# A change to a kernel

A Trainium2 kernel in raw Bass. Each change is traced through the code before it is run; then its result is given, and at the end why.

## The inputs

From the reference program:

~~~python
kernel_name = 'mk_cond_seq_d2_seqx_r2_87fb6e'
~~~

The reference program's inputs, by name, type and shape:

~~~text
x: float32 [8, 512, 512]
cond_2048: float32 [8, 1024]
mask_BxSx1_fk1: float32 [8, 512, 1]
mask_BxS_ik0: int32 [8, 512]
L0_cond_ln_w: float32 [512]
L0_cond_ln_b: float32 [512]
L0_cond_Wq: float32 [512, 512]
L0_cond_bq: float32 [512]
L0_cond_Wk: float32 [512, 512]
L0_cond_bk: float32 [512]
L0_cond_Wv: float32 [512, 512]
L0_cond_bv: float32 [512]
L0_cond_W_emb: float32 [1024, 1024]
L0_cond_b_emb: float32 [1024]
L0_cond_ln2_w: float32 [512]
L0_cond_ln2_b: float32 [512]
L0_cond_W_out: float32 [512, 512]
L0_cond_b_out: float32 [512]
L1_cond_norm_scale: float32 [512]
L1_cond_norm_bias: float32 [512]
L1_cond_Wq: float32 [512, 512]
L1_cond_bq: float32 [512]
L1_cond_Wk: float32 [512, 512]
L1_cond_bk: float32 [512]
L1_cond_Wv: float32 [512, 512]
L1_cond_bv: float32 [512]
L1_cond_film_emb_W: float32 [1024, 1024]
L1_cond_film_emb_b: float32 [1024]
L1_cond_film_norm_scale: float32 [512]
L1_cond_film_norm_bias: float32 [512]
L1_cond_film_out_W: float32 [512, 512]
L1_cond_film_out_b: float32 [512]
~~~

## The kernel

This version passes the check below. Parts that the changes do not touch are left out, as marked.

~~~python
from contextlib import ExitStack
import concourse.bass as bass
from concourse import mybir
P = 128
LAYERS = 2
B, S, D, E = 8, 512, 512, 1024
T = S // P
C = D // P
KE = E // P
UNITS = LAYERS * B
HEADS = (8, 16)
EPS = 1e-5
RING = 6
UP = 2.0**13
NORM_MAX = float(D) ** 0.5 * 1.001
ONE = 2.0**15
MASK_ADD = 1e6
MASKED_OUT = -3e38
EXP_BITS = 0x7F800000
TINY = 2.0**-38
F32 = mybir.dt.float32
F16 = mybir.dt.float16
I32 = mybir.dt.int32
ALU = mybir.AluOpType
ACT = mybir.ActivationFunctionType
AX_X = mybir.AxisListType.X
RMAX = bass.bass_isa.ReduceOp.max
LN_W, LN_B, B_K, LN2_W, LN2_B, B_EMB = 0, 4, 8, 12, 16, 20
COLS = 28
LN, V_BOUND = 7, 4
STAGES = [("K", 0), ("YT", -1), ("V", 0), ("Q", 0), ("XT", 1), ("O", -1), ("Y", 0)]
OFFSET = dict(STAGES)
SLOTS = [(name, i) for name, _ in STAGES for i in range(4)]
def order(u):
    if not isinstance(u, int):
        return SLOTS
    here = [(name, i) for name, i in SLOTS if 0 <= u + OFFSET[name] < UNITS]
    if u == UNITS - 1:
        y = here.index(("Y", 0))
        here = [n for n in here[:y] if n != ("O", 3)] + here[y:]
    if u == UNITS:
        here = [n for n in here if n[0] == "YT"] + [("O'", 3)]
    return here
def slot(name, i):
    return 3 if name == "O'" else slot("O", i) if name == "Y" else SLOTS.index((name, i)) % RING
# ... lines 46 to 55 left out
        before, n = order(now)[place]
        if slot(before, n) == slot(name, i):
            return before.rstrip("'"), n, now + OFFSET[before.rstrip("'")] - (before == "O'")
def build(nc, x_d, emb_d, mask0_d, mask1_d, w_d, bias_d, wemb_d, cols_d, ident_d, blocks_d, out_d):
    with ExitStack() as ctx:
        def sb(name, shape, dt):
            return ctx.enter_context(nc.sbuf_tensor("sb_" + name, shape, dt))
        def sem(name):
            return ctx.enter_context(nc.semaphore(name))
# ... lines 65 to 69 left out
        k_or_qt = sb("k_or_qt", [P, C, S], F32)
        kt_or_y = sb("kt_or_y", [P, T, D], F32)
        v_parts = sb("v_parts", [P, T, D], F32)
        v_or_q = sb("v_or_q", [P, T, D], F32)
        kq_hi = sb("kq_hi", [P, C * S], F16)
# ... lines 75 to 81 left out
        tanh = sb("tanh", [P, 2, S], F32)
# ... lines 83 to 112 left out
        q_max = sb("q_max", [P, T, max(HEADS)], F32)
        q_sum = sb("q_sum", [P, T, max(HEADS)], F32)
        q_recip = sb("q_recip", [P, T, max(HEADS)], F32)
        minus_half = sb("minus_half", [P, T], F32)
# ... lines 117 to 126 left out
        v_peak = sb("v_peak", [P, 1], F32)
        y_up = sb("y_up", [P, LAYERS], F32)
        spare = sb("spare", [P, 6], F32)
        ring = [ctx.enter_context(nc.psum_tensor(f"ring{i}", [P, 512], F32)) for i in range(RING)]
        att_ps = ctx.enter_context(nc.psum_tensor("att_ps", [P, C, P], F32))
        film_ps = ctx.enter_context(nc.psum_tensor("film_ps", [P, 512], F32))
        def bank(name, i):
            return ring[slot(name, i)][:]
        last_o = [att_ps[:].rearrange("p c n -> p (c n)"), film_ps[:], bank("O", 0), bank("O'", 3)]
        def flat16(buffer):
            return buffer[:].rearrange("p a b -> p (a b)").bitcast(F16)
        def parts(buffer):
            return flat16(buffer)[:, 0:T * D], flat16(buffer)[:, T * D:2 * T * D]
        def tile(buffer, a, b):
            return buffer[:, (4 * a + b) * P:(4 * a + b + 1) * P]
        kt_hi, kt_lo = parts(kt_or_y)
        qt_hi, qt_lo = parts(k_or_qt)
        v_hi, v_lo = (half.rearrange("p (t d) -> p t d", t=T) for half in parts(v_parts))
        k_lo, q_lo = parts(k_or_qt)[0], parts(v_or_q)[0]
        v = q = v_or_q
        def xu(b):
            return x[:, bass.ds(b * T, T), :] if not isinstance(b, int) else x[:, b * T:b * T + T, :]
        def xt(b, t):
            return x[:, bass.ds(b * T + t, 1), :].squeeze(1) if not isinstance(b, int) else x[:, b * T + t, :]
        def batch(unit, layer):
            return unit - layer * B
        last_ht_hi, last_ht_lo = xt_hi, xt_lo
        K_, V_, Q_, O_ = range(4)
        HELD = ((0, 1, 2, 3), (4, 0, 1, 2))
        w_stage2 = wemb.rearrange("p a b c -> p (a b c)").rearrange("p (c n) -> p c n", c=C)
        stages = ((w_stage, kt_or_y, v_parts, w_stage), (w_stage, w_stage2, w_stage, w_stage))
        wemb0 = x[:, 4 * T:8 * T, :].rearrange("p (k h) d -> p k (h d)", k=KE)
        x0_loaded = [sem(f"x0_loaded{t}") for t in range(T)]
        x1_loaded, x_loaded = sem("x1_loaded"), sem("x_loaded")
        emb_loaded = sem("emb_loaded")
        cols_loaded, ident_loaded, tables_loaded = sem("cols_loaded"), sem("ident_loaded"), sem("tables_loaded")
        row_bias_loaded = [sem(f"row_bias_loaded{i}") for i in range(LAYERS)]
# ... lines 164 to 175 left out
        FREES = {"K": k_masked, "YT": film_read, "V": v_biased, "Q": q_biased, "XT": xn_ready, "O": x_new, "Y": y_ready}
# ... lines 177 to 179 left out
        turn_allowed = sem("turn_allowed")
        k_hi_ready, k_lo_ready, q_hi_ready, q_lo_ready = sem("k_hi_ready"), sem("k_lo_ready"), sem("q_hi_ready"), sem("q_lo_ready")
        kt_hi_ready, kt_lo_ready, qt_hi_ready, qt_lo_ready = (
            sem("kt_hi_ready"), sem("kt_lo_ready"), sem("qt_hi_ready"), sem("qt_lo_ready"))
        v_hi_ready, v_lo_ready = sem("v_hi_ready"), sem("v_lo_ready")
        att_hi_ready, att_lo_ready = sem("att_hi_ready"), sem("att_lo_ready")
        k_top_ready, k_shift_ready, k_exp, k_recip_ready = sem("k_top_ready"), sem("k_shift_ready"), sem("k_exp"), sem("k_recip_ready")
        q_max_ready, q_centred, q_exp, q_summed, q_recip_ready = (
            sem("q_max_ready"), sem("q_centred"), sem("q_exp"), sem("q_summed"), sem("q_recip_ready"))
        x_stats_ready, x_mv_ready, x_var_ready, x_rstd_ready, x_affine_ready = (
# ... lines 190 to 205 left out
        def _(sp):
            def load_mask(layer, b):
                src = (mask0_d, mask1_d)[layer]
                row = src[b:b + 1, :] if isinstance(b, int) else src[bass.ds(b, 1), :]
                dst = mask_raw[:] if layer == 0 else mask_raw[:].bitcast(I32)
                sp.dma_start(dst, row.broadcast_to([P, S])).then_inc(mask_loaded, 16)
            def load_w(layer, m):
                if (layer, m) == (0, O_):
                    sp.wait_ge(w_ready[0], K_ + 1)
                elif (layer, m) == (1, K_):
                    sp.wait_ge(w_ready[0], O_ + 1)
                elif (layer, m) == (1, Q_):
                    sp.wait_ge(w_ready[1], K_ + 1)
                elif (layer, m) == (1, O_):
                    sp.wait_ge(w_ready[1], Q_ + 1)
                sp.dma_start(stages[layer][m][:], w_d[layer][m].rearrange("(c p) n -> p c n", p=P)).then_inc(w_loaded[m], 16)
            def load_row(dst, src, loaded):
                sp.dma_start(dst, src.rearrange("(a d) -> a d", a=1).broadcast_to([P, D])).then_inc(loaded, 16)
            def load_wemb0(begin, end):
                sp.dma_start(wemb0[:, :, begin:end], wemb_d[0].rearrange("(k p) n -> p k n", p=P)[:, :, begin:end]
                             ).then_inc(wemb0_loaded[begin > 0], 16)
            def load_wemb1(js):
                for j in js:
                    if j == 0:
                        sp.wait_ge(w_ready[1], V_ + 1)
                    if j >= 2:
                        sp.wait_ge(film_summed, 2 * C + j - 1)
                    sp.dma_start(wemb[:, j % 2], wemb_d[1].rearrange("(k p) n -> p k n", p=P)[:, :, j * P:j * P + P]
                                 ).then_inc(wemb_loaded[j % 2], 16)
            def turn(out, source, ready, value, turned):
                sp.wait_ge(ready, value)
                sp.sem_inc(turn_allowed, 1)
                sp.dma_start_transpose(out.rearrange("p (n m) -> p n m", m=P), source).then_inc(turned, 16)
            def step(u, back, following, film=False):
                if following is not None:
                    sp.wait_ge(k_normed, 4 * (u + 1))
# ... lines 242 to 244 left out
                else:
                    sp.wait_ge(w_ready[0], V_ + 1)
                if film:
                    load_wemb1((2, 3))
# ... lines 249 to 265 left out
            def store(b):
                dst = out_d[b] if isinstance(b, int) else out_d[bass.ds(b, 1)].squeeze(0)
                sp.dma_start(dst.rearrange("(t p) d -> p t d", p=P), xu(b)).then_inc(out_stored, 16)
            def load_x(b, loaded):
                sp.dma_start(xu(b), x_d[b].rearrange("(t p) d -> p t d", p=P)).then_inc(loaded, 16)
# ... lines 271 to 312 left out
        def _(pe):
            def take_bank(name, i, u):
                before = previous_user(name, i, u)
                if before is not None:
                    stage, n, unit = before
                    pe.wait_ge(FREES[stage], 4 * unit + n + 1)
                return bank(name, i)
            def product(out, pairs):
                for n, (lhs, rhs) in enumerate(pairs):
                    last = nc.tensor.matmul(out, lhs, rhs, start=(n == 0), stop=(n == len(pairs) - 1))
                return last
            def split_pairs(lhs_hi, lhs_lo, rhs_hi, rhs_lo):
                return [p for c in range(C) for p in ((lhs_hi(c), rhs_hi(c)), (lhs_hi(c), rhs_lo(c)), (lhs_lo(c), rhs_hi(c)))]
            def nothing(i):
                pass
            def project_features(name, u, m, layer, between=nothing):
                hi, lo = w_hi[HELD[layer][m]], w_lo[HELD[layer][m]]
                for i in range(C):
                    f = slice(i * P, i * P + P)
                    out = take_bank(name, i, u)
                    product(out, split_pairs(lambda c: hi[:, c, f], lambda c: lo[:, c, f],
                                             lambda c: xt_hi[:, c, :], lambda c: xt_lo[:, c, :])).then_inc(done[name], 1)
                    between(i)
            def project_tokens(name, u, m, layer, a_hi, a_lo, tiles=range(T), between=nothing):
                hi, lo = w_hi[HELD[layer][m]], w_lo[HELD[layer][m]]
                for i in tiles:
                    s = slice(i * P, i * P + P)
                    out = take_bank(name, i, u)
                    product(out, split_pairs(lambda c: a_hi[:, c, s], lambda c: a_lo[:, c, s],
                                             lambda c: hi[:, c, :], lambda c: lo[:, c, :])).then_inc(done[name.rstrip("'")], 1)
                    between(i)
            def turn(name, i, u, source):
                out = take_bank(name, i, u)
                for j in range(4):
                    last = nc.tensor.transpose(out[:, j * P:j * P + P], source(i, j), ident[:])
                last.then_inc(done[name], 1)
            def turn_x(u):
                for i in range(C):
                    if i == 0:
                        pe.wait_ge(xh_ready, 4 * (u + 2))
                    turn("XT", i, u, lambda c, t: xh_or_h[:, t, c * P:c * P + P])
# ... lines 354 to 368 left out
            def attend(u):
                pe.wait_ge(qt_hi_ready, 16 * (u + 1))
                pe.wait_ge(qt_lo_ready, 16 * (u + 1))
                pe.wait_ge(att_lo_ready, u + 1)
                for t in range(T):
                    out = take_bank("Y", t, u)
                    for c in range(C):
                        hi, lo = tile(qt_hi, t, c), tile(qt_lo, t, c)
                        last = product(out[:, c * P:c * P + P], [(hi, att_hi[:, c, :]), (hi, att_lo[:, c, :]), (lo, att_hi[:, c, :])])
                    last.then_inc(done["Y"], 1)
            def step(u, front, back, following, first=False):
                def film_after(n):
                    return (lambda i: sum_film(front, [n + i] if n + i < (4, 2 * C)[front] else [])) if first else nothing
# ... lines 382 to 389 left out
                if first:
                    pe.wait_ge(w_ready[front], V_ + 1)
                project_tokens("V", u, V_, front, xt_hi, xt_lo, between=film_after((2, 0)[front]))
                if first:
# ... lines 394 to 411 left out
                if back is not None:
                    pe.wait_ge(ht_lo_ready, 4 * u)
                    pe.wait_ge(w_ready[back], O_ + 1)
                    project_tokens("O", u, O_, back, ht_hi, ht_lo, range(T if following is not None else T - 1))
                attend(u)
# ... lines 417 to 456 left out
        def _(dve):
            links = [0]
            def link(ins):
                links[0] += 1
                ins.then_inc(dve_chain, 1)
                dve.wait_ge(dve_chain, links[0])
            def wait_here(semaphore, value, word):
                dve.wait_ge(semaphore, value)
                nc.vector.memset(spare[:, word:word + 1], 0.0)
            def power(layer, n):
                at = (slice(None), layer, slice(n, n + 1))
                link(nc.vector.tensor_scalar(scale_down[at].bitcast(I32), peak_all[at].bitcast(I32), EXP_BITS, None, ALU.bitwise_and))
                link(nc.vector.tensor_scalar(scale_up[at].bitcast(I32), scale_down[at].bitcast(I32), EXP_BITS, None, ALU.bitwise_xor))
            def find_peak(layer, m):
                dve.wait_ge(w_loaded[m], 16 * (layer + 1))
                at = peak[:, layer, m:m + 1]
                link(nc.vector.tensor_reduce(at, stages[layer][m][:].rearrange("p c n -> p (c n)"), AX_X, ALU.max,
                                             apply_absolute_value=True))
                nc.vector.tensor_scalar(at, at, TINY, None, ALU.max).then_inc(w_peak, 1)
            def find_scale(layer, m):
                dve.wait_ge(w_peak_all, 4 * layer + m + 1)
                power(layer, m)
                up, down = scale_up[:, layer, m:m + 1], scale_down[:, layer, m:m + 1]
                nc.vector.tensor_scalar(up, up, UP, None, ALU.mult).then_inc(w_scale_ready, 1)
                if m == O_:
                    link(nc.vector.tensor_scalar(down, down, 0.5 / UP, None, ALU.mult))
                else:
                    link(nc.vector.tensor_scalar(down, down, 0.5 / UP, scale_down[:, layer, LN:LN + 1], ALU.mult, ALU.mult))
                if layer == 0 and m == K_:
                    dve.wait_ge(w_scale_ready, 1)
                    link(nc.vector.tensor_scalar(mask_scale[:], up, scale_up[:, layer, LN:LN + 1], MASK_ADD, ALU.mult, ALU.mult))
            def v_scales(layer):
                bound = peak_all[:, layer, V_BOUND:V_BOUND + 1]
                link(nc.vector.tensor_reduce(bound, bias_v[layer][:], AX_X, ALU.max, apply_absolute_value=True))
                link(nc.vector.tensor_scalar(v_peak[:], peak_all[:, layer, V_:V_ + 1], float(D), peak_all[:, layer, LN:LN + 1],
                                             ALU.mult, ALU.mult))
                link(nc.vector.tensor_tensor(bound, bound, v_peak[:], ALU.add))
                power(layer, V_BOUND)
                up, down = scale_up[:, layer, V_BOUND:V_BOUND + 1], scale_down[:, layer, V_:V_ + 1]
                link(nc.vector.tensor_scalar(up, up, UP, None, ALU.mult))
                link(nc.vector.tensor_scalar(down, down, up, None, ALU.mult))
                link(nc.vector.tensor_scalar(y_up[:, layer:layer + 1], up, ONE, None, ALU.mult))
                link(nc.vector.tensor_scalar(bias_v[layer][:], bias_v[layer][:], up, None, ALU.mult))
            def split_low(m):
                for c in range(C):
                    dve.wait_ge(w_hi_ready, 4 * m + c + 1)
                    last = nc.vector.scalar_tensor_tensor(out=w_lo[m][:, c, :], in0=stages[0][m][:, c, :],
                                                          scalar=scale_up[:, 0, m:m + 1], in1=w_hi[m][:, c, :],
                                                          op0=ALU.mult, op1=ALU.subtract)
                last.then_inc(w_ready[0], 1)
            def ln_peaks(layer):
                for n, at in ((4, LN_W), (5, LN_B)):
                    link(nc.vector.tensor_reduce(peak[:, layer, n:n + 1], cols[:, layer, at:at + C], AX_X, ALU.max,
                                                 apply_absolute_value=True))
                at = peak[:, layer, LN:LN + 1]
                link(nc.vector.scalar_tensor_tensor(out=at, in0=peak[:, layer, 4:5], scalar=NORM_MAX,
                                                    in1=peak[:, layer, 5:6], op0=ALU.mult, op1=ALU.add))
                nc.vector.tensor_scalar(at, at, TINY, None, ALU.max).then_inc(ln_peak, 1)
            def ln_scales(layer):
                dve.wait_ge(ln_peak_all, layer + 1)
                power(layer, LN)
                up, down = scale_up[:, layer, LN:LN + 1], scale_down[:, layer, LN:LN + 1]
                link(nc.vector.tensor_scalar(up, up, UP, None, ALU.mult))
                link(nc.vector.tensor_scalar(down, down, 0.5 / UP, None, ALU.mult))
                nc.vector.tensor_scalar(ln_now[:, layer, 0, :], cols[:, layer, LN_W:LN_W + C], up, None, ALU.mult).then_inc(ln_ready, 1)
                nc.vector.tensor_scalar(ln_now[:, layer, 1, :], cols[:, layer, LN_B:LN_B + C], up, None, ALU.mult).then_inc(ln_ready, 1)
            def prepare_film(layer):
                wide = lambda at: cols[:, layer, at:at + C].unsqueeze(2).broadcast_to([P, C, B])
                dve.wait_ge(film_summed, 2 * C * (layer + 1))
                ins = nc.vector.tensor_tensor(film_f[:], film_ps[:, 0:2 * C * B].rearrange("p (j b) -> p j b", b=B),
                                              cols[:, layer, B_EMB:B_EMB + 2 * C].unsqueeze(2).broadcast_to([P, 2 * C, B]), ALU.add)
                ins.then_inc(film_ps_read, 1)
                dve.wait_ge(film_ps_read, layer + 1)
                link(nc.vector.tensor_scalar(film_f[:, 0:C, :], film_f[:, 0:C, :], 1.0, None, ALU.add))
                link(nc.vector.tensor_tensor(film_g[:], film_f[:, 0:C, :], wide(LN2_W), ALU.mult))
                link(nc.vector.tensor_tensor(film_s[:], film_f[:, 0:C, :], wide(LN2_B), ALU.mult))
                link(nc.vector.tensor_tensor(film_s[:], film_s[:], film_f[:, C:2 * C, :], ALU.add))
                link(nc.vector.tensor_reduce(peak[:, layer, 4:5], film_g[:].rearrange("p c b -> p (c b)"), AX_X, ALU.max,
                                             apply_absolute_value=True))
                link(nc.vector.tensor_reduce(peak[:, layer, 5:6], film_s[:].rearrange("p c b -> p (c b)"), AX_X, ALU.max,
                                             apply_absolute_value=True))
                link(nc.vector.scalar_tensor_tensor(out=peak[:, layer, 6:7], in0=peak[:, layer, 4:5], scalar=NORM_MAX,
                                                    in1=peak[:, layer, 5:6], op0=ALU.mult, op1=ALU.add))
                nc.vector.tensor_scalar(peak[:, layer, 6:7], peak[:, layer, 6:7], TINY, None, ALU.max).then_inc(film_peak, 1)
                dve.wait_ge(film_peak_all, layer + 1)
                power(layer, 6)
                link(nc.vector.tensor_scalar(scale_up[:, layer, 6:7], scale_up[:, layer, 6:7], UP, None, ALU.mult))
                link(nc.vector.tensor_scalar(scale_down[:, layer, 6:7], scale_down[:, layer, 6:7], 0.5 / UP, None, ALU.mult))
                table = lambda kind: film[layer][:, :, kind, :].rearrange("p b c -> p c b")
                up = scale_up[:, layer, 6:7]
                link(nc.vector.tensor_scalar(table(0), film_g[:], 0.5, None, ALU.mult))
                link(nc.vector.tensor_scalar(table(1), film_s[:], 0.5, None, ALU.mult))
                link(nc.vector.tensor_scalar(table(2), film_g[:], 0.5, up, ALU.mult, ALU.mult))
                link(nc.vector.tensor_scalar(table(3), film_s[:], 0.5, up, ALU.mult, ALU.mult))
                link(nc.vector.tensor_tensor(down_o[:, layer:layer + 1], scale_down[:, layer, O_:O_ + 1],
                                             scale_down[:, layer, 6:7], ALU.mult))
            def x_statistics(unit, layer):
                b = batch(unit, layer)
                if layer == 1:
                    dve.wait_ge(x_new, 4 * (b + 1))
                for t in range(T):
                    if isinstance(unit, int) and unit == 0:
                        dve.wait_ge(x0_loaded[t], 16)
                    nc.vector.bn_stats(x_stats[:, t, :], xt(b, t)).then_inc(x_stats_ready, 1)
                wait_here(x_stats_ready, 4 * (unit + 1), 4)
                for t in range(T):
                    nc.vector.bn_aggr(x_mean_var[:, t, :], x_stats[:, t, :]).then_inc(x_mv_ready, 1)
                dve.wait_ge(x_mv_ready, 4 * (unit + 1))
                nc.vector.tensor_scalar(x_var[:], x_mean_var[:, :, 1], EPS, None, ALU.add).then_inc(x_var_ready, 1)
            def x_affine(unit):
                dve.wait_ge(x_rstd_ready, unit + 1)
                nc.vector.scalar_tensor_tensor(out=x_add[:], in0=x_mean_var[:, :, 0], scalar=-1.0, in1=x_rstd[:],
                                               op0=ALU.mult, op1=ALU.mult).then_inc(x_affine_ready, 1)
            def step(u, front, back, following, prep=None):
                u_is_first = isinstance(u, int) and u == 0
                def residual(tiles, unit, banks=[bank("O", t) for t in range(T)]):
                    dve.wait_ge(x_biased, unit + 1)
                    b = batch(unit, back)
                    for t in tiles:
                        dve.wait_ge(done["O"], 4 * unit + t + 1)
                        nc.vector.scalar_tensor_tensor(out=xt(b, t), in0=banks[t], scalar=down_o[:, back:back + 1],
                                                       in1=xt(b, t), op0=ALU.mult, op1=ALU.add).then_inc(x_new, 1)
                if back is not None:
                    b = batch(u - 1, back)
                    src = film[back][:, b] if isinstance(b, int) else film[back][:, bass.ds(b, 1)].squeeze(1)
                    nc.vector.tensor_copy(film_now[:], src).then_inc(film_now_ready, 1)
                if prep == 1:
                    find_peak(1, K_)
                if front is not None:
                    heads = HEADS[front]
                    dve.wait_ge(mask_loaded, 16 * (u + 1))
                    if front == 0:
                        nc.vector.tensor_scalar(mask_add[:], mask_raw[:], 1.0, mask_scale[:], ALU.subtract, ALU.mult
                                                ).then_inc(mask_ready, 1)
                        nc.vector.tensor_scalar(mask_raw[:], mask_raw[:], ONE, None, ALU.mult).then_inc(mask_factor_ready, 1)
                    else:
                        mask_int = mask_raw[:].bitcast(I32)
# ... lines 594 to 606 left out
                    dve.wait_ge(k_masked, 4 * (u + 1))
                    nc.vector.tensor_tensor(k_top[:], k_max[:], bias_k, ALU.add).then_inc(k_top_ready, 1)
                    dve.wait_ge(k_top_ready, u + 1)
                    nc.vector.tensor_tensor(k_shift[:], bias_k, k_top[:], ALU.subtract).then_inc(k_shift_ready, 1)
                if following is not None:
                    x_statistics(u + 1, following)
# ... lines 613 to 627 left out
                def split_k():
                    for i in range(C):
                        dve.wait_ge(k_hi_ready, 4 * u + i + 1)
                        if i:
                            dve.wait_ge(k_lo_ready, 4 * u + i)
                        nc.vector.tensor_tensor(k_lo[:, i * S:i * S + S], k_or_qt[:, i, :], kq_hi[:, i * S:i * S + S], ALU.subtract
                                                ).then_inc(k_lo_ready, 1)
                if back is None:
                    split_k()
                if back is not None:
                    for c in range(C):
                        if c == 2 and front is not None:
                            split_k()
                        if front is None:
                            dve.wait_ge(film_read, 4 * (u - 1) + c + 1)
                            link(nc.vector.tensor_scalar(xh_or_h[:, c, :], bank("YT", c), film_now[:, 2, c:c + 1],
                                                         film_now[:, 3, c:c + 1], ALU.mult, ALU.add))
                            if c == 1:
                                residual((T - 1,), u - 2, {T - 1: bank("O'", T - 1)})
                        else:
                            dve.wait_ge(film_read, 4 * (u - 1) + c + 1)
                        nc.vector.scalar_tensor_tensor(out=xh_or_h[:, c, :], in0=tanh[:, c % 2, :], scalar=1.0,
                                                       in1=xh_or_h[:, c, :], op0=ALU.add, op1=ALU.mult).then_inc(h_ready, 1)
                    if front is None:
                        residual(range(T), u - 1, last_o)
                if u_is_first:
                    split_low(Q_)
                    ln_scales(1)
                if front is not None:
                    for t in range(T):
                        dve.wait_ge(done["V"], 4 * u + t + 1)
                        nc.vector.scalar_tensor_tensor(out=v[:, t, :], in0=bank("V", t), scalar=scale_down[:, front, V_:V_ + 1],
                                                       in1=bias_v[front][:], op0=ALU.mult, op1=ALU.add).then_inc(v_biased, 1)
                if u_is_first:
                    find_peak(0, O_)
                if following is not None:
                    x_affine(u + 1)
                if u_is_first:
                    find_scale(0, O_)
                if front is not None:
                    by_head = lambda a: a.rearrange("p (h e) -> p h e", h=heads)
                    wide = lambda a: a.unsqueeze(2).broadcast_to([P, heads, D // heads])
                    def sum_q(t):
                        dve.wait_ge(q_exp, 4 * u + t + 1)
                        nc.vector.tensor_reduce(q_sum[:, t, 0:heads], by_head(q[:, t, :]), AX_X, ALU.add).then_inc(q_summed, 1)
                    if prep == 2:
                        dve.wait_ge(bias_q1_loaded, 16)
                    for t in range(T):
                        dve.wait_ge(v_lo_ready, 4 * u + t + 1)
                        dve.wait_ge(done["Q"], 4 * u + t + 1)
                        nc.vector.scalar_tensor_tensor(out=q[:, t, :], in0=bank("Q", t), scalar=scale_down[:, front, Q_:Q_ + 1],
                                                       in1=bias_q[:], op0=ALU.mult, op1=ALU.add).then_inc(q_biased, 1)
                        dve.wait_ge(q_biased, 4 * u + t + 1)
                        nc.vector.tensor_reduce(q_max[:, t, 0:heads], by_head(q[:, t, :]), AX_X, ALU.max).then_inc(q_max_ready, 1)
                        dve.wait_ge(q_max_ready, 4 * u + t + 1)
                        nc.vector.tensor_tensor(by_head(q[:, t, :]), by_head(q[:, t, :]), wide(q_max[:, t, 0:heads]),
                                                ALU.subtract).then_inc(q_centred, 1)
                        if t:
                            sum_q(t - 1)
                if front is not None:
                    dve.wait_ge(att_summed, u + 1)
                    if front == 0:
                        for c in range(C):
                            last = nc.vector.scalar_tensor_tensor(out=att[:, c, :], in0=att_ps[:, c, :],
                                                                  scalar=k_recip[:, c:c + 1], in1=blocks[:, 0, :],
                                                                  op0=ALU.mult, op1=ALU.mult)
                    else:
                        last = nc.vector.tensor_tensor(att[:], att_ps[:], blocks[:, 1:2, :].broadcast_to([P, C, P]), ALU.mult)
                    last.then_inc(att_ready, 1)
                    sum_q(T - 1)
                    for t in range(T):
                        dve.wait_ge(q_hi_ready, 4 * u + t + 1)
                        if t:
                            dve.wait_ge(q_lo_ready, 4 * u + t)
                        nc.vector.scalar_tensor_tensor(out=q_lo[:, t * D:t * D + D], in0=q[:, t, :], scalar=ONE,
                                                       in1=kq_hi[:, t * D:t * D + D], op0=ALU.mult, op1=ALU.subtract
                                                       ).then_inc(q_lo_ready, 1)
                    dve.wait_ge(q_summed, 4 * (u + 1))
                    nc.vector.tensor_scalar(q_sum[:, :, 0:heads], q_sum[:, :, 0:heads], y_up[:, front:front + 1], None, ALU.mult
                                            ).then_inc(q_sum_scaled, 1)
                    dve.wait_ge(q_sum_scaled, u + 1)
                    nc.vector.reciprocal(q_recip[:, :, 0:heads], q_sum[:, :, 0:heads]).then_inc(q_recip_ready, 1)
                if prep:
                    find_peak(1, V_ if prep == 1 else O_)
                if back is not None and following is not None:
                    residual(range(2), u - 1)
                if prep:
                    find_scale(1, V_ if prep == 1 else O_)
                if prep == 1:
                    v_scales(1)
                if back is not None and following is not None:
                    residual((2, 3), u - 1)
                if front is not None and following is None:
                    residual(range(T - 1), u - 1)
                if front is not None:
                    dve.wait_ge(q_recip_ready, u + 1)
                    for t in range(T + 1):
                        if t < T:
                            dve.wait_ge(done["Y"], 4 * u + t + 1)
                            nc.vector.tensor_tensor(by_head(kt_or_y[:, t, :]), by_head(bank("Y", t)),
                                                    wide(q_recip[:, t, 0:heads]), ALU.mult).then_inc(y_ready, 1)
                        if t:
                            dve.wait_ge(y_ready, 4 * u + t)
                            nc.vector.bn_stats(y_stats[:, t - 1, :], kt_or_y[:, t - 1, :]).then_inc(y_stats_ready, 1)
                    wait_here(y_stats_ready, 4 * (u + 1), 5)
                    for t in range(T):
                        nc.vector.bn_aggr(y_mean_var[:, t, :], y_stats[:, t, :]).then_inc(y_mv_ready, 1)
                    dve.wait_ge(y_mv_ready, 4 * (u + 1))
                    nc.vector.tensor_scalar(y_var[:], y_mean_var[:, :, 1], EPS, None, ALU.add).then_inc(y_var_ready, 1)
                    dve.wait_ge(y_rstd_ready, u + 1)
                    nc.vector.scalar_tensor_tensor(out=y_add[:], in0=y_mean_var[:, :, 0], scalar=-1.0, in1=y_rstd[:],
                                                   op0=ALU.mult, op1=ALU.mult).then_inc(y_affine_ready, 1)
                if u_is_first:
                    prepare_film(0)
                    split_low(O_)
                if prep == 1:
                    find_peak(1, Q_)
                if prep == 2:
                    prepare_film(1)
            nc.vector.memset(minus_half[:], -0.5).then_inc(consts_ready, 1)
            x_statistics(0, 0)
            dve.wait_ge(cols_loaded, 16)
            ln_peaks(0)
            x_affine(0)
            ln_scales(0)
            dve.wait_ge(emb_loaded, 16)
            link(nc.vector.tensor_scalar(emb_half[:], emb[:], 0.5, None, ALU.mult))
            dve.wait_ge(emb_tanh_ready, 1)
            nc.vector.scalar_tensor_tensor(out=emb[:], in0=emb_tanh[:], scalar=1.0, in1=emb_half[:], op0=ALU.add, op1=ALU.mult
                                           ).then_inc(emb_ready, 1)
            find_peak(0, K_)
            dve.wait_ge(tables_loaded, 16)
            find_scale(0, K_)
            split_low(K_)
            find_peak(0, V_)
            for c in range(C):
                dve.wait_ge(xt_hi_ready, c + 1)
                nc.vector.tensor_tensor(xt_lo[:, c, :], xh_or_h[:, c, :], xt_hi[:, c, :], ALU.subtract).then_inc(xt_lo_ready, 1)
            find_scale(0, V_)
            find_peak(0, Q_)
            split_low(V_)
            find_scale(0, Q_)
            dve.wait_ge(row_bias_loaded[0], 48)
            v_scales(0)
            dve.wait_ge(x1_loaded, 16)
            step(0, 0, None, 0)
# ... lines 774 to 784 left out
        def _(act):
            def split_high(layer, m):
                act.wait_ge(w_scale_ready, 4 * layer + m + 1)
                if layer == 1 and m != K_:
                    act.wait_ge(done[("K", "V", "Q")[HELD[1][m]]], 4 * B)
                hi, w, up = w_hi[HELD[layer][m]], stages[layer][m], scale_up[:, layer, m:m + 1]
                if layer == 0:
                    for c in range(C):
                        nc.scalar.activation(hi[:, c, :], w[:, c, :], ACT.Copy, scale=up).then_inc(w_hi_ready, 1)
                else:
                    for c in range(C):
                        nc.scalar.activation(w[:, c, :], w[:, c, :], ACT.Copy, scale=up).then_inc(w_scaled, 1)
                    for c in range(C):
                        act.wait_ge(w_scaled, 4 * m + c + 1)
                        nc.scalar.copy(hi[:, c, :], w[:, c, :]).then_inc(w_hi_ready, 1)
            def normalise_x(unit, layer, after_h):
                b = batch(unit, layer)
                act.wait_ge(x_affine_ready, unit + 1)
                if after_h is not None:
                    act.wait_ge(ht_lo_ready, 4 * after_h)
                elif unit:
                    act.wait_ge(xt_lo_ready, 4 * unit)
                for t in range(T):
                    nc.scalar.activation(xh_or_h[:, t, :], xt(b, t), ACT.Identity, bias=x_add[:, t:t + 1],
                                         scale=x_rstd[:, t:t + 1]).then_inc(xh_ready, 1)
            def turned_x(unit, layer):
                act.wait_ge(done["XT"], 4 * (unit + 1))
                for c in range(C):
                    nc.scalar.activation(xh_or_h[:, c, :], bank("XT", c), ACT.Identity, bias=ln_now[:, layer, 1, c:c + 1],
                                         scale=ln_now[:, layer, 0, c:c + 1]).then_inc(xn_ready, 1)
                for c in range(C):
                    act.wait_ge(xn_ready, 4 * unit + c + 1)
                    nc.scalar.copy(xt_hi[:, c, :], xh_or_h[:, c, :]).then_inc(xt_hi_ready, 1)
            def step(u, front, back, following, prep=None):
                def high(c):
                    act.wait_ge(h_ready, 4 * (u - 1) + c + 1)
                    nc.scalar.copy((ht_hi if front is not None else last_ht_hi)[:, c, :], xh_or_h[:, c, :]).then_inc(ht_hi_ready, 1)
                if back is not None:
                    act.wait_ge(y_affine_ready, u)
                    for t in range(T):
                        nc.scalar.activation(kt_or_y[:, t, :], kt_or_y[:, t, :], ACT.Identity, bias=y_add[:, t:t + 1],
                                             scale=y_rstd[:, t:t + 1]).then_inc(yh_ready, 1)
                if prep:
                    split_high(1, K_ if prep == 1 else Q_)
                if front is not None:
                    act.wait_ge(k_shift_ready, u + 1)
                    for i in range(C):
                        nc.scalar.activation(k_or_qt[:, i, :], k_or_qt[:, i, :], ACT.Exp, bias=k_shift[:, i:i + 1],
                                             accum_out=k_sum[:, i:i + 1]).then_inc(k_exp, 1)
                def high_k():
                    if not isinstance(u, int) or u:
                        act.wait_ge(qt_hi_ready, 16 * u)
                    for i in range(C):
                        act.wait_ge(k_normed, 4 * u + i + 1)
                        nc.scalar.copy(kq_hi[:, i * S:i * S + S], k_or_qt[:, i, :]).then_inc(k_hi_ready, 1)
                if back is None:
                    high_k()
                if back is not None:
                    act.wait_ge(film_now_ready, u)
                    for c in range(C):
                        if c == 2 and front is not None:
                            high_k()
                        act.wait_ge(done["YT"], 4 * (u - 1) + c + 1)
                        if c >= 2:
                            act.wait_ge(h_ready, 4 * (u - 1) + c - 1)
                        turned = nc.scalar.activation(tanh[:, c % 2, :], bank("YT", c), ACT.Tanh, bias=film_now[:, 1, c:c + 1],
                                                      scale=film_now[:, 0, c:c + 1])
                        if front is None:
                            turned.then_inc(film_read, 1)
                            if c:
                                high(c - 1)
                            continue
                        nc.scalar.activation(xh_or_h[:, c, :], bank("YT", c), ACT.Identity, bias=film_now[:, 3, c:c + 1],
                                             scale=film_now[:, 2, c:c + 1]).then_inc(film_read, 1)
                    for c in range(C) if front is not None else (C - 1,):
                        high(c)
                if front is not None:
                    for t in range(T):
                        act.wait_ge(v_biased, 4 * u + t + 1)
                        nc.scalar.copy(v_hi[:, t, :], v[:, t, :]).then_inc(v_hi_ready, 1)
                if following is not None:
                    normalise_x(u + 1, following, u if back is not None else None)
                if front is not None:
                    for t in range(T):
                        act.wait_ge(q_centred, 4 * u + t + 1)
                        nc.scalar.activation(q[:, t, :], q[:, t, :], ACT.Exp).then_inc(q_exp, 1)
                        if t == 0:
                            act.wait_ge(kt_hi_ready, 16 * (u + 1))
                        act.wait_ge(q_exp, 4 * u + t + 1)
                        nc.scalar.activation(kq_hi[:, t * D:t * D + D], q[:, t, :], ACT.Copy, scale=ONE).then_inc(q_hi_ready, 1)
                    act.wait_ge(att_ready, u + 1)
                    nc.scalar.copy(att_hi[:], att[:]).then_inc(att_hi_ready, 1)
                if following is not None:
                    turned_x(u + 1, following)
                if isinstance(u, int) and u == 0:
                    split_high(0, O_)
                if prep:
                    split_high(1, V_ if prep == 1 else O_)
            act.wait_ge(consts_ready, 1)
            nc.scalar.activation(warm[:], minus_half[:, 0:1], ACT.Tanh)
            act.wait_ge(emb_loaded, 16)
            nc.scalar.activation(emb_tanh[:], emb[:], ACT.Tanh, scale=0.5).then_inc(emb_tanh_ready, 1)
            normalise_x(0, 0, None)
            split_high(0, K_)
            act.wait_ge(ln_ready, 2)
            turned_x(0, 0)
            split_high(0, V_)
            split_high(0, Q_)
            step(0, 0, None, 0)
            with act.Fori(1, B - 1) as u:
                step(u, 0, 0, 0)
            act.wait_ge(ln_ready, 4)
            step(B - 1, 0, 0, 1, prep=1)
            step(B, 1, 0, 1, prep=2)
# ... lines 899 to 903 left out
        def _(pool):
            def x_power(unit):
                pool.wait_ge(x_var_ready, unit + 1)
                nc.gpsimd.tensor_tensor(x_rstd[:], x_var[:], minus_half[:], ALU.pow).then_inc(x_rstd_ready, 1)
            def y_power(u):
                pool.wait_ge(y_var_ready, u + 1)
                nc.gpsimd.tensor_tensor(y_rstd[:], y_var[:], minus_half[:], ALU.pow).then_inc(y_rstd_ready, 1)
            def x_low_part(unit):
                for c in range(C):
                    pool.wait_ge(xt_hi_ready, 4 * unit + c + 1)
                    nc.gpsimd.tensor_tensor(xt_lo[:, c, :], xh_or_h[:, c, :], xt_hi[:, c, :], ALU.subtract).then_inc(xt_lo_ready, 1)
            def v_low_part(u):
                for t in range(T):
                    pool.wait_ge(v_hi_ready, 4 * u + t + 1)
                    nc.gpsimd.tensor_tensor(v_lo[:, t, :], v[:, t, :], v_hi[:, t, :], ALU.subtract).then_inc(v_lo_ready, 1)
            def att_low_part(u):
                pool.wait_ge(att_hi_ready, u + 1)
                nc.gpsimd.tensor_tensor(att_lo[:], att[:], att_hi[:], ALU.subtract).then_inc(att_lo_ready, 1)
            def add_bias(unit, layer):
                b = batch(unit, layer)
                pool.wait_ge(xh_ready, 4 * (unit + 1))
                nc.gpsimd.tensor_tensor(xu(b), xu(b), bias_o[:].unsqueeze(1).broadcast_to([P, T, D]), ALU.add
                                        ).then_inc(x_biased, 1)
            def prepare_w(layer, m):
                pool.wait_ge(w_peak, 4 * layer + m + 1)
                nc.gpsimd.partition_all_reduce(peak_all[:, layer, m:m + 1], peak[:, layer, m:m + 1], P, RMAX).then_inc(w_peak_all, 1)
            def split_low(m):
                for c in range(C):
                    pool.wait_ge(w_hi_ready, 4 * (4 + m) + c + 1)
                    last = nc.gpsimd.tensor_tensor(w_lo[HELD[1][m]][:, c, :], stages[1][m][:, c, :], w_hi[HELD[1][m]][:, c, :],
                                                   ALU.subtract)
                last.then_inc(w_ready[1], 1)
            def prepare_ln(layer):
                pool.wait_ge(ln_peak, layer + 1)
                nc.gpsimd.partition_all_reduce(peak_all[:, layer, LN:LN + 1], peak[:, layer, LN:LN + 1], P, RMAX).then_inc(ln_peak_all, 1)
            def prepare_film(layer):
                pool.wait_ge(film_peak, layer + 1)
                nc.gpsimd.partition_all_reduce(peak_all[:, layer, 6:7], peak[:, layer, 6:7], P, RMAX).then_inc(film_peak_all, 1)
            def step(u, front, back, following, prep=None):
                if prep:
                    prepare_w(1, K_ if prep == 1 else Q_)
                if prep:
                    split_low(K_ if prep == 1 else Q_)
                if following is not None:
                    x_power(u + 1)
                if back is not None:
                    hi, lo = (ht_hi, ht_lo) if front is not None else (last_ht_hi, last_ht_lo)
                    for c in range(C):
                        pool.wait_ge(ht_hi_ready, 4 * (u - 1) + c + 1)
                        nc.gpsimd.tensor_tensor(lo[:, c, :], xh_or_h[:, c, :], hi[:, c, :], ALU.subtract
                                                ).then_inc(ht_lo_ready, 1)
                if front is not None:
                    v_low_part(u)
                if prep == 1:
                    pool.wait_ge(bias_o1_loaded, 16)
                if following is not None:
                    add_bias(u + 1, following)
                if front is not None:
                    att_low_part(u)
                if prep:
                    prepare_w(1, V_ if prep == 1 else O_)
                if following is not None:
                    x_low_part(u + 1)
                if front is not None:
                    y_power(u)
                if prep:
                    split_low(V_ if prep == 1 else O_)
                if prep == 2:
                    prepare_film(1)
            pool.wait_ge(consts_ready, 1)
            x_power(0)
            prepare_ln(0)
            prepare_w(0, K_)
            prepare_w(0, V_)
            prepare_w(0, Q_)
            x_power(1)
            pool.wait_ge(row_bias_loaded[0], 48)
            add_bias(0, 0)
            prepare_ln(1)
            v_low_part(0)
            prepare_w(0, O_)
            add_bias(1, 0)
            att_low_part(0)
            x_low_part(1)
            y_power(0)
            prepare_film(0)
            with pool.Fori(1, B - 1) as u:
                step(u, 0, 0, 0)
# ... lines 992 to 997 left out
_W = (("L0_cond_Wk", "L0_cond_Wv", "L0_cond_Wq", "L0_cond_W_out"),
      ("L1_cond_Wk", "L1_cond_Wv", "L1_cond_Wq", "L1_cond_film_out_W"))
_ROWS = (("L0_cond_bv", "L0_cond_bq", "L0_cond_b_out"),
         ("L1_cond_bv", "L1_cond_bq", "L1_cond_film_out_b"))
_WEMB = ("L0_cond_W_emb", "L1_cond_film_emb_W")
_COLS = (("L0_cond_ln_w", "L0_cond_ln_b", "L0_cond_bk", "L0_cond_ln2_w", "L0_cond_ln2_b", "L0_cond_b_emb"),
         ("L1_cond_norm_scale", "L1_cond_norm_bias", "L1_cond_bk", "L1_cond_film_norm_scale",
          "L1_cond_film_norm_bias", "L1_cond_film_emb_b"))
def kernel(**inputs):
# ... lines 1007 to 1010 left out
    def by_partition(rows, n):
        rows = rows.reshape(*rows.shape[:-1], n, P)
        return np.ascontiguousarray(np.moveaxis(rows, -1, 0))
# ... lines 1014 to 1027 left out
    ap = {k[3:]: nc.dram_tensor(k, v.shape, mybir.dt.from_np(v.dtype), kind="ExternalInput").ap() for k, v in arrays.items()}
    out = nc.dram_tensor("out_0", (B, S, D), F32, kind="ExternalOutput").ap()
# ... lines 1030 to 1035 left out
~~~

## The check

Each version is built for the chip and then run in the instruction-level simulator with its race detector on. The run must end, and the outputs must be finite and agree with the reference within bounds. A version can fail by a data race, a semaphore race, a deadlock, NaN or inf, wrong values, a read of memory that it has not written, or a refusal by the build. The simulator fills memory that was never written with NaN and refuses most reads of bytes that still belong to an earlier tile.

## Change 1, to the kernel above

~~~diff
--- before.py
+++ after.py
@@ -142,7 +142,7 @@
         kt_hi, kt_lo = parts(kt_or_y)
         qt_hi, qt_lo = parts(k_or_qt)
         v_hi, v_lo = (half.rearrange("p (t d) -> p t d", t=T) for half in parts(v_parts))
-        k_lo, q_lo = parts(k_or_qt)[0], parts(v_or_q)[0]
+        k_lo, q_lo = parts(k_or_qt)[0], flat16(tanh)
         v = q = v_or_q
         def xu(b):
             return x[:, bass.ds(b * T, T), :] if not isinstance(b, int) else x[:, b * T:b * T + T, :]
@@ -548,6 +548,7 @@
                 link(nc.vector.tensor_scalar(table(1), film_s[:], 0.5, None, ALU.mult))
                 link(nc.vector.tensor_scalar(table(2), film_g[:], 0.5, up, ALU.mult, ALU.mult))
                 link(nc.vector.tensor_scalar(table(3), film_s[:], 0.5, up, ALU.mult, ALU.mult))
+            def output_scale(layer):
                 link(nc.vector.tensor_tensor(down_o[:, layer:layer + 1], scale_down[:, layer, O_:O_ + 1],
                                              scale_down[:, layer, 6:7], ALU.mult))
             def x_statistics(unit, layer):
@@ -667,9 +668,11 @@
                 if front is not None:
                     by_head = lambda a: a.rearrange("p (h e) -> p h e", h=heads)
                     wide = lambda a: a.unsqueeze(2).broadcast_to([P, heads, D // heads])
-                    def sum_q(t):
-                        dve.wait_ge(q_exp, 4 * u + t + 1)
-                        nc.vector.tensor_reduce(q_sum[:, t, 0:heads], by_head(q[:, t, :]), AX_X, ALU.add).then_inc(q_summed, 1)
+                    def low_q(t):
+                        dve.wait_ge(q_hi_ready, 4 * u + t + 1)
+                        nc.vector.scalar_tensor_tensor(out=q_lo[:, t * D:t * D + D], in0=q[:, t, :], scalar=ONE,
+                                                       in1=kq_hi[:, t * D:t * D + D], op0=ALU.mult, op1=ALU.subtract
+                                                       ).then_inc(q_lo_ready, 1)
                     if prep == 2:
                         dve.wait_ge(bias_q1_loaded, 16)
                     for t in range(T):
@@ -683,7 +686,7 @@
                         nc.vector.tensor_tensor(by_head(q[:, t, :]), by_head(q[:, t, :]), wide(q_max[:, t, 0:heads]),
                                                 ALU.subtract).then_inc(q_centred, 1)
                         if t:
-                            sum_q(t - 1)
+                            low_q(t - 1)
                 if front is not None:
                     dve.wait_ge(att_summed, u + 1)
                     if front == 0:
@@ -694,29 +697,31 @@
                     else:
                         last = nc.vector.tensor_tensor(att[:], att_ps[:], blocks[:, 1:2, :].broadcast_to([P, C, P]), ALU.mult)
                     last.then_inc(att_ready, 1)
-                    sum_q(T - 1)
+                    low_q(T - 1)
                     for t in range(T):
-                        dve.wait_ge(q_hi_ready, 4 * u + t + 1)
-                        if t:
-                            dve.wait_ge(q_lo_ready, 4 * u + t)
-                        nc.vector.scalar_tensor_tensor(out=q_lo[:, t * D:t * D + D], in0=q[:, t, :], scalar=ONE,
-                                                       in1=kq_hi[:, t * D:t * D + D], op0=ALU.mult, op1=ALU.subtract
-                                                       ).then_inc(q_lo_ready, 1)
+                        nc.vector.tensor_reduce(q_sum[:, t, 0:heads], by_head(q[:, t, :]), AX_X, ALU.add).then_inc(q_summed, 1)
                     dve.wait_ge(q_summed, 4 * (u + 1))
                     nc.vector.tensor_scalar(q_sum[:, :, 0:heads], q_sum[:, :, 0:heads], y_up[:, front:front + 1], None, ALU.mult
                                             ).then_inc(q_sum_scaled, 1)
                     dve.wait_ge(q_sum_scaled, u + 1)
                     nc.vector.reciprocal(q_recip[:, :, 0:heads], q_sum[:, :, 0:heads]).then_inc(q_recip_ready, 1)
-                if prep:
-                    find_peak(1, V_ if prep == 1 else O_)
+                if prep == 1:
+                    find_peak(1, V_)
+                if prep == 2:
+                    prepare_film(1)
                 if back is not None and following is not None:
                     residual(range(2), u - 1)
-                if prep:
-                    find_scale(1, V_ if prep == 1 else O_)
+                if prep == 2:
+                    find_peak(1, O_)
                 if prep == 1:
-                    v_scales(1)
+                    find_scale(1, V_)
                 if back is not None and following is not None:
-                    residual((2, 3), u - 1)
+                    residual((2,), u - 1)
+                if prep == 2:
+                    find_scale(1, O_)
+                    output_scale(1)
+                if back is not None and following is not None:
+                    residual((3,), u - 1)
                 if front is not None and following is None:
                     residual(range(T - 1), u - 1)
                 if front is not None:
@@ -739,11 +744,11 @@
                                                    op0=ALU.mult, op1=ALU.mult).then_inc(y_affine_ready, 1)
                 if u_is_first:
                     prepare_film(0)
+                    output_scale(0)
                     split_low(O_)
                 if prep == 1:
+                    v_scales(1)
                     find_peak(1, Q_)
-                if prep == 2:
-                    prepare_film(1)
             nc.vector.memset(minus_half[:], -0.5).then_inc(consts_ready, 1)
             x_statistics(0, 0)
             dve.wait_ge(cols_loaded, 16)
@@ -841,6 +846,7 @@
                     high_k()
                 if back is not None:
                     act.wait_ge(film_now_ready, u)
+                    act.wait_ge(qt_lo_ready, 16 * u)
                     for c in range(C):
                         if c == 2 and front is not None:
                             high_k()
@@ -960,16 +966,18 @@
                     add_bias(u + 1, following)
                 if front is not None:
                     att_low_part(u)
-                if prep:
-                    prepare_w(1, V_ if prep == 1 else O_)
+                if prep == 1:
+                    prepare_w(1, V_)
+                if prep == 2:
+                    prepare_film(1)
                 if following is not None:
                     x_low_part(u + 1)
+                if prep == 2:
+                    prepare_w(1, O_)
                 if front is not None:
                     y_power(u)
                 if prep:
                     split_low(V_ if prep == 1 else O_)
-                if prep == 2:
-                    prepare_film(1)
             pool.wait_ge(consts_ready, 1)
             x_power(0)
             prepare_ln(0)
~~~

### Trace

1. The diff in order:
 - `q_lo` moves from the first half of `v_or_q` to `flat16(tanh)`.
 - The `down_o` product leaves `prepare_film` and becomes `output_scale`.
 - `sum_q` becomes `low_q`, which runs inside the Q loop; the `q_sum` reductions follow after `att`.
 - In the vector engine's tail, `prepare_film(1)`, `find_peak(1, O_)`, `find_scale(1, O_)`, `output_scale(1)` and `residual` are reordered for `prep == 2`, and `v_scales(1)` goes to the end of the `prep == 1` step.
 - `output_scale(0)` follows `prepare_film(0)`.
 - The scalar engine gains `act.wait_ge(qt_lo_ready, 16 * u)`.
 - On GpSimd, `prepare_film(1)` moves before `x_low_part` and `prepare_w(1, O_)` after it.

2. Size of the new `q_lo`. `tanh` is `[P, 2, S]` F32, so 2·512·4 = 4096 bytes per partition, or 2048 F16. `low_q` writes `t * D:t * D + D` for t = 0..3, which ends at 2048. This equals the old half, T·D = 2048. No SBUF is added, and the vector engine may write F16 to SBUF.

3. Does the `q_lo` write collide with `tanh` values of the same step? At u = 1 the scalar engine writes `tanh[:, c % 2, :]` for c = 0..3, each followed by an Identity that increments `film_read`. The vector engine waits `film_read` up to 4·0 + 4 before its c = 3 `h_ready` instruction, and `low_q(0)` comes later in its own FIFO queue. The last scalar write is therefore ordered, and the remaining overlap is an earlier read before a later write on the vector engine, which in between waits for `q_biased`, raised by a vector instruction after that read. At u = 0 `back` is None, so `tanh` is not written at all. No conflict within a step.

4. Does the next step's Tanh overwrite `q_lo` while the transpose DMA still reads it? Step u now waits `qt_lo_ready` at 16·u. One transpose per unit adds 16, as PE's `16 * (u + 1)` in `attend(u)` shows. At u = 1 the wait needs 16 (unit 0), at u = 8 it needs 128, and at the last back-only step it needs 16·UNITS = 256. The Trainium skill's DMA page says that only the full count means that all data landed, and here full multiples are awaited. The wait sits before the c loop, so it covers c = 0 too. The SP body of `step` is left out; the consumer named by `q_lo` and `qt_lo_ready` is taken from the printed waits.

5. Can that wait hang, or be met by a later transpose? `act.wait_ge(y_affine_ready, u)` earlier in the same step already needs Y of u−1, and `attend` waits for `qt_lo_ready` at 16·u. The new wait adds no cycle. The unit-u transpose needs `low_q` of step u, which the vector engine reaches only after `film_read`, itself after this wait. No later increment can stand in.

6. `low_q` data. It reads `q[:, t, :]` (Exp result) and `kq_hi`. The scalar engine waits `q_exp` before the Copy to `kq_hi` and increments `q_hi_ready` on that Copy. `dve.wait_ge(q_hi_ready, 4 * u + t + 1)` thus covers both. The removed `q_lo_ready` wait guarded `q_lo` lying over `q` tiles 0 and 1; that overlap is gone.

7. Could the earlier wait deadlock? At t = 1 the vector engine now needs `q_hi_ready` 4u+1, which needs `kt_hi_ready` at 16·(u+1). Before, at t = 2, `q_exp` 4u+2 already lay behind that same scalar wait. The K transposes come from `k_hi_ready`; Q tile 2 is not among the printed conditions for them. No cycle appears.

8. The moved sums lost their `q_exp` wait. `low_q(T - 1)` waits `q_hi_ready` 4u+4 just before them, which implies every Exp. `q` is not overwritten until `v_biased` of u+1 on the same engine. `q_summed` reaches 4(u+1) before the scaling. `kq_hi` is next written in step u+1, after `y_affine_ready`, so after these reads.

9. `prepare_film(1)` at u = B = 8 now precedes `residual`. It waits `film_summed` at 2·4·2 = 16. Could those sums come after `attend`, whose banks wait for `x_new`? V carries `film_after(0)`, sums 0..3; the rest of the sums are in lines 394 to 411 or later, which are left out. The printed O and `attend` contain no sums, and `film_after` is a projection's `between` argument, so nothing printed places sums after Y. The suspicion stays unproved and carries the main residual risk.

10. GpSimd against the vector engine at step B. GpSimd finishes `att_low_part`, then waits `film_peak` 2, which the vector engine gives after `q_recip`, needing nothing from `x_low_part`. The vector engine waits `film_peak_all` 2, which GpSimd serves. Next come `residual(range(2))`, then `find_peak(1, O_)`: `w_loaded[O_]` = 32 needs `w_ready[1]` ≥ 3, which comes from `split_low(Q_)` at the step's start. `residual((2,))` needs O 2, whose slot 22 % 6 = 4 was XT 0's; `xn_ready` comes from `turned_x`, independent of this tail. GpSimd's `x_low_part` needs only `xt_hi_ready`, then `prepare_w(1, O_)` waits `w_peak` 8. `find_scale(1, O_)` waits `w_peak_all` 8. The chain runs through.

11. Values of the scales. `output_scale(1)` follows both linked factors, index 6 from `prepare_film` and `O_` from `find_scale`. `output_scale(0)` follows `find_scale(0, O_)` and `prepare_film(0)`. `down_o[:, 1]` is first read by the residuals with back = 1, later. Film tables of layer 1 are a separate `film[1]`.

12. `v_scales(1)` runs later in step 7, after `find_scale(1, V_)` and before step 8's `v_biased`. Its `scale_down`, `bias_v[1]` and `y_up` have no printed reader in between. The `link` counter is emitted in program order, outside the loop, so its counts hold.

13. Weighing. No fault is established. The riskiest new access is `q_lo` in `tanh` across steps, closed by `act.wait_ge(qt_lo_ready, 16 * u)`; what is left open is the unseen placement of the layer-1 film sums. The forecast is that the build, run and values hold.

Verdict before the run: it passes the check (chance of passing: 86 in 100).

### Result

The version passed the check.

## Why change 1 passed

A near version read memory that it had not written, or went out of bounds:

~~~text
RuntimeError: Attempt to read data for sbuf tensor sb_scale_down (id: 55) accessed memory that's uninitialized
~~~

From that version to this one:

~~~diff
--- before.py
+++ after.py
@@ -549,4 +549,5 @@
                 link(nc.vector.tensor_scalar(table(2), film_g[:], 0.5, up, ALU.mult, ALU.mult))
                 link(nc.vector.tensor_scalar(table(3), film_s[:], 0.5, up, ALU.mult, ALU.mult))
+            def output_scale(layer):
                 link(nc.vector.tensor_tensor(down_o[:, layer:layer + 1], scale_down[:, layer, O_:O_ + 1],
                                              scale_down[:, layer, 6:7], ALU.mult))
@@ -719,4 +720,5 @@
                 if prep == 2:
                     find_scale(1, O_)
+                    output_scale(1)
                 if back is not None and following is not None:
                     residual((3,), u - 1)
@@ -743,4 +745,5 @@
                 if u_is_first:
                     prepare_film(0)
+                    output_scale(0)
                     split_low(O_)
                 if prep == 1:
~~~

The easiest place to break is the product `scale_down[:, layer, O_:O_ + 1]` times `scale_down[:, layer, 6:7]` for layer 1. Its first factor is written only by `find_scale(1, O_)`, through `power` and a linked multiply. The change moves `prepare_film(1)` to just after the `q_recip` reciprocal, ahead of `find_peak(1, O_)` and `find_scale(1, O_)`.

In the near version the product was still the last instruction of `prepare_film`, so the vector engine read column `O_` of layer 1 before anything had written it. The message names `sb_scale_down` as uninitialized. It does not name the column, but layer 1's `O_` is the likely one: column 6 is written a few lines earlier in the same function, and layer 0's `O_` by `find_scale(0, O_)` before `prepare_film(0)`.

Here `def output_scale(layer):` takes the product out, and `output_scale(1)` stands after `find_scale(1, O_)`. Both factors are then written and waited for through `link`. Layer 0 keeps its product through `output_scale(0)`.

The kernel before the change was protected by order: `prepare_film(1)` closed the step, after `find_scale(1, O_)`. The deciding rule, that every byte is written before its first read, comes from the check's statement and the message.

The trace in hindsight. The forecast was right. Step 11 decided it: `output_scale(1)` follows both linked factors, index 6 from `prepare_film` and `O_` from `find_scale`. It did not spell out that the product inside the moved `prepare_film(1)` would read an unwritten column. 

Step 9 rested on left-out lines about where the layer-1 film sums are issued, and step 4 left the SP body unseen. The pass settles both doubts for this simulator run: `film_summed` reached 16 without a hang, and no race was reported on `q_lo`. A run on a chip is not run.

To carry over. When a preparation function is moved earlier past a scale computation, check each operand it reads, down to the column, for a writer that still comes first; one trailing product can depend on the step that was overtaken.
